# A change to a kernel

A Trainium2 kernel in raw Bass. Each change is traced through the code before it is run; then its result is given, and at the end why.

## The inputs

The reference program's inputs, by name, type and shape:

~~~text
x: float32 [8, 512, 512]
ctx_1024: float32 [8, 512, 512]
g_xattn: float32 [1]
g_ffn: float32 [1]
L0_xattn_Wq: float32 [512, 512]
L0_xattn_bq: float32 [512]
L0_xattn_Wk: float32 [512, 512]
L0_xattn_bk: float32 [512]
L0_xattn_Wv: float32 [512, 512]
L0_xattn_bv: float32 [512]
L0_xattn_Wo: float32 [512, 512]
L0_xattn_bo: float32 [512]
L0_xattn_w1: float32 [64, 3]
L0_xattn_b1: float32 [64]
L0_xattn_w2: float32 [64, 64]
L0_xattn_b2: float32 [64]
L0_xattn_w3: float32 [1, 64]
L0_xattn_b3: float32 [1]
L0_ffn_w1: float32 [2048, 512]
L0_ffn_w2: float32 [512, 2048]
~~~

## The kernel

This version passes the check below. Parts that the changes do not touch are left out, as marked.

~~~python
import math
from contextlib import ExitStack
import concourse.bass as bass
from concourse import mybir
F32 = mybir.dt.float32
F16 = mybir.dt.float16
F8 = mybir.dt.float8e4
ALU = mybir.AluOpType
ACT = mybir.ActivationFunctionType
AX = mybir.AxisListType
P = 128
B, S, D = 8, 512, 512
H, DK = 16, 32
HID = 2048
DH = 64
T = S // P
C = D // P
KC = HID // P
NB = HID // S
G4 = P // DK
EPS = 1e-5
WSCALE = 64.0
QSCALE = 1.0 / math.sqrt(DK)
LOG_T_MIN, LOG_T_MAX = math.log(0.1), math.log(10.0)
SHIFT = 3 * DK
MAGIC = float(3 * 2 ** 22 + 0x6600)
OFFSET = 1536.0
SETS = C * T
A_SETS = 40
A_DENSE = (2,) * (C + T) + (1,) * (T + C)
assert A_SETS + sum(A_DENSE) == H * T
LINKS_NORM, LINKS_W, LINKS_M, LINKS_F = 5 * C, 6, 11, 5 * T
SETUP_STEPS = G4 + 2 + 8
class Turn:
    def __init__(self, step, first):
        self.step, self.first = step, first
    def __add__(self, n):
        return Turn(self.step, self.first + n)
    def __sub__(self, n):
        return Turn(self.step, self.first - n)
    def __mul__(self, n):
        return Turn(self.step * n, self.first * n)
class Waits:
    def __init__(self, eng, stood):
        self.eng, self.stood, self.multiples, self.turn = eng, stood, {}, None
        self.value = eng.alloc_register("wait_value")
    def start_turn(self, turn):
        self.turn, self.fresh = turn, set()
    def wait_ge(self, semaphore, value):
        if not isinstance(value, Turn):
            self.eng.wait_ge(semaphore, value)
            return
        if value.step not in self.fresh:
            if value.step not in self.multiples:
                self.multiples[value.step] = self.eng.alloc_register(f"turn_times_{value.step}")
            self.eng.reg_mul(self.multiples[value.step], self.turn, value.step)
            self.fresh.add(value.step)
        self.eng.reg_add(self.value, self.multiples[value.step], value.first)
        self.eng.wait_ge(semaphore, self.value)
    def stand(self):
        if self.turn is not None and self.fresh:
            self.eng.sem_inc(self.stood, 1)
def bank_uses(has_s, has_p, has_b, has_a):
    def some(stage, count, present=True):
        return [(stage, k) for k in range(count)] if present else []
# ... lines 66 to 79 left out
USES = {-1: bank_uses(False, True, False, False), 0: bank_uses(True, True, False, True),
        1: bank_uses(False, True, True, True), 7: bank_uses(False, False, True, True),
        8: bank_uses(False, False, True, False)}
USES_ALL = len(USES[1])
MM = 4
assert USES_ALL % MM == 0
UNUSED = -(len(USES[-1]) + len(USES[0])) % MM
STARTS = {-1: UNUSED, 0: UNUSED + len(USES[-1]), 1: UNUSED + len(USES[-1]) + len(USES[0])}
STARTS[7] = STARTS[1] + 6 * USES_ALL
STARTS[8] = STARTS[7] + len(USES[7])
def mm_use(i, stage, k=0):
    if isinstance(i, int) and not 1 <= i <= 6:
        n = STARTS[i] + USES[i][stage, k]
        return n % MM, n // MM
    n = STARTS[1] + USES[1][stage, k]
    return n % MM, (i - 1) * (USES_ALL // MM) + n // MM
def nth(b, per, k):
    return (b + 1) * per + k
class Chain:
    def __init__(self, waits, sem, per, b):
        self.waits, self.sem, self.per, self.base, self.n = waits, sem, per, nth(b, per, 0), 0
    def link(self, instruction):
        instruction.then_inc(self.sem, 1)
        self.n += 1
        self.waits.wait_ge(self.sem, self.base + self.n)
    def end(self):
        assert self.n == self.per, (self.n, self.per)
def iterations(eng, waits, body):
    body(-1, 1)
    body(0, 0)
    with eng.Fori(0, 3) as turn:
        waits.start_turn(turn)
        body(Turn(2, 1), 1)
        body(Turn(2, 2), 0)
    waits.turn = None
    body(7, 1)
    body(8, 0)
def stages(i):
    if isinstance(i, int):
        return 0 <= i < B, 1 <= i <= B, i + 1 < B
    return True, True, True
def flamingo_kernel(nc, x, ctxT, g_xattn, g_ffn, WqT, bq, WkT, bk, WvT, bv, WoT, bo,
                    w1T, b1, w2T, b2, w3T, b3, f1T, f2T, out):
    with ExitStack() as ctx:
        def sb(name, shape, dt=F32):
            return ctx.enter_context(nc.sbuf_tensor(name, shape, dt))
        def sem(name):
            return ctx.enter_context(nc.semaphore(name))
# ... lines 128 to 134 left out
        region1 = sb("region1", [P, 2, T * S])
        probs = region1[:, :, :].rearrange("p s (g q) -> p s g q", g=G4)
        wstage = region1
        stage_q = region1[:, 0, :].bitcast(F16).rearrange("p (l g n) -> p l g n", l=2, g=C)
        xin = region1[:, 1, :].rearrange("p (t n) -> p t n", t=T)
        xq = region1[:, 1, :].rearrange("p (t n) -> p t n", t=T)
        hq = region1[:, 1, :]
        region2 = sb("region2", [P, 6, S])
        stage_k = region2[:, 0:4, :].bitcast(F16).rearrange("p s (r n) -> p (s r) n", r=2) \
            .rearrange("p (l g) n -> p l g n", l=2)
        qk32 = region2[:, 4:6, :]
        hT = [region2[:, s:s + 2, :].bitcast(F16).rearrange("p s (k n) -> p (s k) n", n=P) for s in (4, 2)]
        region3 = sb("region3", [P, 2, S])
        part_pos = region3[:, 0, :]
        part_neg = region3[:, 1, :]
        x_split = [r[:, :, :].bitcast(F16).rearrange("p s (l n) -> p s l n", l=2)[:, s, :, :]
                   for r in (region3, sb("x_more", [P, 2, S])) for s in range(2)]
        xqT = region3[:, :, :].bitcast(F16).rearrange("p s (c n) -> p (s c) n", c=2)
        region4 = sb("region4", [P, T * S])
        xT = region4[:, :].bitcast(F16).rearrange("p (l c n) -> p l c n", l=2, c=C)
        yT = xT
        hbuf = [region4[:, :], region1[:, 0, :]]
        etile = sb("etile", [P, 2, S])
        cin = sb("cin", [P, 2, S])
        c_hi = sb("c_hi", [P, C, S], F16)
        c_lo = sb("c_lo", [P, C, S], F16)
        xres = sb("xres", [P, T, D])
        spare = qst[1][:, :, :].bitcast(F32).rearrange("p (s h) n -> p s (h n)", s=2)
# ... lines 163 to 169 left out
        bqk = sb("bqk", [P, 2, C])
# ... lines 171 to 179 left out
        tg_w = sb("tg_w", [P, 1])
# ... lines 181 to 209 left out
        def bank(name):
            return ctx.enter_context(nc.psum_tensor(name, [P, S], F32))
# ... lines 212 to 215 left out
        mm_ps = mm_own + b_ps
# ... lines 217 to 222 left out
        qst_in, kst_in, mrow_in = sem("qst_in"), sem("kst_in"), sem("mrow_in")
# ... lines 224 to 227 left out
        mm_full = [sem(f"mm_full{n}") for n in range(MM)]
        mm_free = [sem(f"mm_free{n}") for n in range(MM)]
        per = {}
        def per_batch(name, events):
            s = sem(name)
            per[name] = (s, events)
            return s
# ... lines 235 to 241 left out
        o_norm = per_batch("o_norm", C)
        y_sum = per_batch("y_sum", C)
        y_hi = per_batch("y_hi", C)
        y_done = per_batch("y_done", C)
        norm_link = per_batch("norm_link", LINKS_NORM)
        res_ready = per_batch("res_ready", 1)
        mv2_done = per_batch("mv2_done", 1)
        var2_eps = per_batch("var2_eps", 1)
        rstd2_done = per_batch("rstd2_done", 1)
        w_link = per_batch("w_link", LINKS_W)
        xq_done = per_batch("xq_done", T)
        p_link = per_batch("p_link", 1)
        v_done = per_batch("v_done", 1)
        mv1_done = per_batch("mv1_done", 1)
        var1_eps = per_batch("var1_eps", 1)
        rstd1_done = per_batch("rstd1_done", 1)
        x_hi_done = per_batch("x_hi_done", T)
        x_lo_done = per_batch("x_lo_done", T)
        c_half = per_batch("c_half", C)
        c_done = per_batch("c_done", C)
        qk_hi_done = per_batch("qk_hi_done", 2 * C)
        qk_lo_done = per_batch("qk_lo_done", 2 * C)
        m_link = per_batch("m_link", LINKS_M)
        feat_done = per_batch("feat_done", 1)
        logt_done = per_batch("logt_done", 1)
        expt_done = per_batch("expt_done", 1)
        inv2t_done = per_batch("inv2t_done", 1)
        f_link = per_batch("f_link", LINKS_F)
        hq_done = per_batch("hq_done", T)
        def slot_of(n):
            return (n % G4) * C + n // G4
        def dense_tiles(point):
            first = A_SETS + sum(A_DENSE[:point])
            return range(first, first + A_DENSE[point])
        def set_tiles(s):
            first = A_SETS * s // SETS
            return {g: first + g for g in range(A_SETS * (s + 1) // SETS - first)}
        block = ctx.enter_context(nc.Block())
        @block.sync
        def _(sp):
            sp_waits = Waits(sp, stood)
            def at(b):
                return b if isinstance(b, int) else sp_waits.turn * b.step + b.first
            def load_x(b):
                if isinstance(b, int) and b == 1:
                    sp_waits.wait_ge(f_tern, 8)
                elif not (isinstance(b, int) and b == 0):
                    sp_waits.wait_ge(set_used, nth(b - 2, SETS, SETS))
                sp.dma_start(xin[:, :, :], x[at(b)].rearrange("(t p) d -> p t d", p=P)).then_inc(x_in, 16)
            def load_c(b, c):
                sp_waits.wait_ge(c_done, nth(b, C, c - 1))
                sp.dma_start(cin[:, c % 2, :], ctxT[at(b), c * P:(c + 1) * P, :]) \
                    .then_inc(c_in[c % 2], 16)
            def load_res(b):
                sp_waits.wait_ge(out_done, (b + 1) * 16 * T)
                sp.dma_start(xres[:, :, :], x[at(b)].rearrange("(t p) d -> p t d", p=P)).then_inc(res_in, 16)
            def stack(b, par):
                for stage, dst, s_in, first in ((stage_k, kst[par], kst_in, 0), (stage_q, qst[par], qst_in, C)):
                    sp_waits.wait_ge(qk_lo_done, nth(b, 2 * C, first + C))
                    for slot, part in enumerate((0, 0, 1) if first == 0 else (0, 1, 0)):
                        for g in range(G4):
                            sp.dma_start(dst[slot * DK:(slot + 1) * DK, g * C:(g + 1) * C, :],
                                         stage[g * DK:(g + 1) * DK, part, :, :]).then_inc(s_in, 16)
# ... lines 305 to 347 left out
            def load_w(n, wT):
                sp.dma_start(w_from[n].rearrange("p (c n) -> p c n", c=C),
                             wT.rearrange("(c p) n -> p c n", p=P)).then_inc(w_in[n], 16)
# ... lines 351 to 374 left out
        SMALL_LOADS = 12 * 16
        @block.gpsimd
        def _(pool):
# ... lines 378 to 394 left out
            def split_c(b, c):
                pool_waits.wait_ge(c_in[c % 2], b * (16 * C // 2) + 16 * (c // 2 + 1))
                pool_waits.stand()
                pool.tensor_copy(c_hi[:, c, :], cin[:, c % 2, :]).then_inc(c_half, 1)
                pool_waits.wait_ge(c_half, nth(b, C, c + 1))
                pool.tensor_tensor(c_lo[:, c, :], cin[:, c % 2, :], c_hi[:, c, :], ALU.subtract).then_inc(c_done, 1)
            def split_y(b, G):
                pool_waits.wait_ge(o_norm, nth(b, C, G + 1))
                pool.tensor_tensor(part_pos, part_pos, part_neg, ALU.add).then_inc(y_sum, 1)
                pool_waits.wait_ge(y_sum, nth(b, C, G + 1))
                pool_waits.stand()
                pool.tensor_copy(yT[:, 0, G, :], part_pos).then_inc(y_hi, 1)
                pool_waits.wait_ge(y_hi, nth(b, C, G + 1))
                pool.tensor_tensor(yT[:, 1, G, :], part_pos, yT[:, 0, G, :], ALU.subtract).then_inc(y_done, 1)
            def inverse_deviation(b, mv, mv_done, with_eps, rstd, done):
                pool_waits.wait_ge(mv_done, nth(b, 1, 1))
                pool_waits.stand()
                pool.tensor_scalar(rstd[:, :], mv[:, :, 1], EPS, None, ALU.add).then_inc(with_eps, 1)
                pool_waits.wait_ge(with_eps, nth(b, 1, 1))
                pool.tensor_tensor(rstd[:, :], rstd[:, :], neg_half[:, :], ALU.pow).then_inc(done, 1)
            def body(i, par):
                has_a, has_b, has_p = stages(i)
                if isinstance(i, int) and i == 0:
                    pool_waits.wait_ge(setup_dve, SETUP_STEPS)
                if has_b:
                    pool_waits.wait_ge(res_in, i * 16)
                    for t in range(T):
                        ins = pool.tensor_tensor(xres[:, t, :], xres[:, t, :], bo_row[:, :], ALU.add)
                    ins.then_inc(res_ready, 1)
                for s in range(SETS):
                    if has_b and s % T == 1 and s > 1:
                        split_y(i - 1, s // T - 1)
                    if has_p and s % T == 0:
                        split_c(i + 1, s // T)
                def split_qk(n):
                    pool_waits.wait_ge(qk_hi_done, nth(i + 1, 2 * C, n + 1))
                    stage = stage_k if n < C else stage_q
                    pool.tensor_tensor(stage[:, 1, n % C, :], qk32[:, n % 2, :], stage[:, 0, n % C, :],
                                       ALU.subtract).then_inc(qk_lo_done, 1)
                def split_x(t):
                    pool_waits.wait_ge(x_hi_done, nth(i + 1, T, t + 1))
                    pool.tensor_tensor(x_split[t][:, 1, :], xin[:, t, :], x_split[t][:, 0, :], ALU.subtract) \
                        .then_inc(x_lo_done, 1)
# ... lines 438 to 441 left out
                        split_y(i - 1, C - 1)
                if has_p:
                    inverse_deviation(i + 1, mv1, mv1_done, var1_eps, rstd1, rstd1_done)
                    for t in range(T):
                        split_x(t)
                if has_b:
                    inverse_deviation(i - 1, mv2, mv2_done, var2_eps, rstd2, rstd2_done)
                if has_p:
                    for n in range(C, 2 * C):
                        split_qk(n)
                    for t in range(T):
                        if isinstance(i, int) and i == -1 and t == 0:
                            pool_waits.wait_ge(small_in, SMALL_LOADS)
                        bank_n, before = mm_use(i, "V", t)
                        pool_waits.wait_ge(mm_free[bank_n], before + 1)
                        ins = pool.tensor_tensor(vbuf[1 - par][:, t, :], vbuf[1 - par][:, t, :], bv_row[:, :], ALU.add)
                        if t == T - 1:
                            ins.then_inc(v_done, 1)
            iterations(pool, pool_waits, body)
        @block.scalar
        def _(act):
            act_waits = Waits(act, stood)
            def weight_hi(n, name):
                act_waits.wait_ge(w_in[name], 16)
                nc.scalar.activation(w_hi[name][:, :, :].rearrange("p c n -> p (c n)"), w_from[name],
                                     ACT.Copy, scale=WSCALE).then_inc(w_hi_done, 1)
            weight_hi(0, "k")
            weight_hi(1, "v")
            act_waits.wait_ge(small_in, SMALL_LOADS)
            nc.scalar.activation(tg[:, :], gates[:, :], ACT.Tanh).then_inc(setup_tanh, 1)
            weight_hi(2, "q")
            weight_hi(3, "o")
            def first_exp(b, k):
                n, t = k // T, k % T
                act_waits.wait_ge(a_max, nth(b, H * T, k + 1))
                act_waits.wait_ge(a_stat, nth(b, H * T, k - 1))
                nc.scalar.activation(etile[:, k % 2, :], a_ps[k % 2][:, :], ACT.Exp,
                                     bias=nmax[:, slot_of(n), t:t + 1], scale=1.0).then_inc(a_exp, 1)
            def second_exp(b, s, g):
                slot = slot_of(G4 * (s // T) + g)
                act_waits.wait_ge(b_full, nth(b, H * T, G4 * s + g + 1))
                if s == 0 and g == 0:
                    act_waits.wait_ge(inv2t_done, nth(b, 1, 1))
                if g == 0:
                    act_waits.wait_ge(set_used, nth(b, SETS, s - 1))
                nc.scalar.activation(probs[:, s % 2, g, :], b_ps[g % 2][:, :], ACT.Exp,
                                     scale=inv2t[:, slot:slot + 1]).then_inc(b_exp, 1)
            def body(i, par):
                has_a, has_b, has_p = stages(i)
                for s in range(SETS):
# ... lines 492 to 496 left out
                    if isinstance(i, int) and i == 0 and s < 8:
                        act_waits.wait_ge(f_in[s % 2], 16 * (s // 2 + 1))
                        nc.scalar.activation(wstage[:, s % 2, :], wstage[:, s % 2, :], ACT.Abs,
                                             accum_out=wabs[:, s // 4, s % 4:s % 4 + 1]).then_inc(f_abs, 1)
                def tiles_a(point):
                    for k in dense_tiles(point) if has_a else ():
                        first_exp(i, k)
                def qk_out(n, stage):
                    kq = 1 if n < C else 0
                    bank_n, before = mm_use(i, stage, n % C)
                    act_waits.wait_ge(mm_full[bank_n], before + 1)
                    if n >= 2:
                        act_waits.wait_ge(qk_lo_done, nth(i + 1, 2 * C, n - 1))
                    nc.scalar.activation(qk32[:, n % 2, :], mm_ps[bank_n][:, :], ACT.Identity,
                                         bias=bqk[:, kq, n % C:n % C + 1],
                                         scale=(1.0 if kq else QSCALE) / WSCALE,
                                         accum_out=qksum[1 - par][:, kq * C + n % C:kq * C + n % C + 1]) \
                        .then_inc(mm_free[bank_n], 1)
                if isinstance(i, int) and i == -1:
                    act_waits.wait_ge(bqk_in, 32)
                for n in range(C):
                    tiles_a(n)
                    if has_p:
                        qk_out(n, "K")
                for t in range(T):
                    tiles_a(C + t)
                    if has_p:
                        bank_n, before = mm_use(i, "V", t)
                        act_waits.wait_ge(mm_full[bank_n], before + 1)
                        nc.scalar.activation(vbuf[1 - par][:, t, :], mm_ps[bank_n][:, :], ACT.Copy,
                                             scale=1.0 / WSCALE).then_inc(mm_free[bank_n], 1)
                for t in range(T):
                    tiles_a(C + T + t)
                for t in range(T) if has_p else ():
                    bank_n, before = mm_use(i, "X", t)
                    act_waits.wait_ge(mm_full[bank_n], before + 1)
                    nc.scalar.activation(xT[:, :, :, t * P:(t + 1) * P].rearrange("p l c n -> p (l c) n"),
                                         mm_16[bank_n], ACT.Copy).then_inc(mm_free[bank_n], 1)
                if isinstance(i, int) and i == -1:
                    act_waits.wait_ge(setup_dve, SETUP_STEPS)
                for n in range(C):
                    tiles_a(C + 2 * T + n)
                    if has_p:
                        qk_out(C + n, "Q")
                    for t in range(1, T, 2) if has_b and n == 1 else ():
                        bank_n, before = mm_use(i, "xq", t)
                        act_waits.wait_ge(mm_full[bank_n], before + 1)
                        nc.scalar.activation(xqT[:, :, t * P:(t + 1) * P], mm_16[bank_n][:, 0:C, :], ACT.Copy,
                                             bias=-OFFSET).then_inc(mm_free[bank_n], 1)
                def mlp(n, hid):
                    bank_n, before = mm_use(i, "M", n + 1)
                    act_waits.wait_ge(mm_full[bank_n], before + 1)
                    nc.scalar.activation(hid[:, :], mm_ps[bank_n][0:DH, 0:H], ACT.Gelu,
                                         bias=b12[:, n:n + 1]).then_inc(mm_free[bank_n], 1)
                def gelus(t):
                    if t >= 2:
                        act_waits.wait_ge(hq_done, nth(i - 1, T, t - 1))
                    if t == 1 and has_p:
                        act_waits.wait_ge(qst_in, (i + 2) * 16 * 3 * G4)
                    for n in range(NB):
                        bank_n, before = mm_use(i, f"up{t}", n)
                        act_waits.wait_ge(mm_full[bank_n], before + 1)
                        nc.scalar.activation(hbuf[t % 2][:, n * S:(n + 1) * S], mm_ps[bank_n][:, :],
                                             ACT.Gelu, scale=xmax[:, 3, t:t + 1]).then_inc(mm_free[bank_n], 1)
                def hidden_out(t):
                    if t == 0 and has_p:
                        act_waits.wait_ge(qk_lo_done, nth(i + 1, 2 * C, 2 * C))
                    if t == 1 and has_p:
                        act_waits.wait_ge(kst_in, (i + 2) * 16 * 3 * G4)
                    bank_n, before = mm_use(i, f"turn{t}", 0)
                    act_waits.wait_ge(mm_full[bank_n], before + 1)
                    nc.scalar.activation(hT[t % 2][:, 0:KC // 2, :], mm_16[bank_n], ACT.Copy, bias=-OFFSET) \
                        .then_inc(mm_free[bank_n], 1)
                if has_b:
                    gelus(0)
                    gelus(1)
                if has_a:
                    bank_n, before = mm_use(i, "M", 0)
                    act_waits.wait_ge(mm_full[bank_n], before + 1)
                    nc.scalar.activation(mrow[:, :], mm_ps[bank_n][0:H * T, 0:P], ACT.Copy) \
                        .then_inc(mm_free[bank_n], 1)
                    mlp(0, hid1)
                for t in range(T):
# ... lines 580 to 585 left out
                if has_a:
                    act_waits.wait_ge(logt_done, nth(i, 1, 1))
                    nc.scalar.activation(expt[:, :], logt[:, :], ACT.Exp, scale=-1.0).then_inc(expt_done, 1)
            iterations(act, act_waits, body)
        @block.vector
        def _(dve):
# ... lines 592 to 598 left out
            def weight_lo(n, name):
                dve_waits.wait_ge(w_hi_done, n + 1)
                vec.scalar_tensor_tensor(out=w_lo[name][:, :, :].rearrange("p c n -> p (c n)"),
                                         in0=w_from[name], scalar=WSCALE,
                                         in1=w_hi[name][:, :, :].rearrange("p c n -> p (c n)"),
                                         op0=ALU.mult, op1=ALU.subtract).then_inc(w_lo_done, 1)
# ... lines 605 to 618 left out
            def row_max(b, k):
                dve_waits.wait_ge(a_full, nth(b, H * T, k + 1))
                vec.tensor_reduce(nmax[:, slot_of(k // T), k % T:k % T + 1], a_ps[k % 2][:, :], AX.X, ALU.max,
                                  negate=True).then_inc(a_max, 1)
            def row_stat(b, k):
                dve_waits.wait_ge(a_exp, nth(b, H * T, k + 1))
                vec.bn_stats(stat[:, slot_of(k // T) * T + k % T, :], etile[:, k % 2, :]).then_inc(a_stat, 1)
            def tile_a(b, k):
                row_max(b, k)
                if k > 0:
                    row_stat(b, k - 1)
            def normalise(b, G, part):
                c = Chain(dve_waits, norm_link, LINKS_NORM, b)
                c.n = 5 * G + (0, 3, 4)[part]
                o, z = oz_ps[G % 2]
                if part == 0:
                    dve_waits.wait_ge(set_used, nth(b, SETS, T * (G + 1)))
                    dve_waits.wait_ge(y_done, nth(b, C, G))
                    c.link(vec.transpose(part_neg, z[:, :]))
                    c.link(vec.tensor_scalar(zinv[:, :], part_neg.rearrange("p (j c) -> p j c", c=DK)[:, :, 0],
                                             1e-30, None, ALU.max))
                    c.link(vec.reciprocal(zinv[:, :], zinv[:, :]))
                elif part == 1:
                    c.link(vec.transpose(part_neg, zinv[:, :].unsqueeze(2).broadcast_to([P, S // DK, DK])))
                else:
                    c.link(vec.scalar_tensor_tensor(out=part_pos, in0=o[:, :], scalar=0.0, in1=part_neg,
                                                    op0=ALU.max, op1=ALU.mult))
                    vec.scalar_tensor_tensor(out=part_neg, in0=o[:, :], scalar=0.0, in1=part_neg,
                                             op0=ALU.min, op1=ALU.mult).then_inc(o_norm, 1)
# ... lines 648 to 662 left out
                                         qkprod[:, :].unsqueeze(1).broadcast_to([P, G4, C]),
                                         qmask[:, :].unsqueeze(2).broadcast_to([P, G4, C]), ALU.mult))
                c.link(vec.tensor_reduce(feat[:, 1, :], nmax[:, :, :], AX.X, ALU.add))
                vec.tensor_reduce(feat[:, 2, :], square.rearrange("p (h t) -> p h t", t=T), AX.X, ALU.add) \
                    .then_inc(feat_done, 1)
                c.end()
            def residual(i, t):
                if t == 0:
                    dve_waits.wait_ge(res_ready, nth(i - 1, 1, 1))
                bank_n, before = mm_use(i, "W", t)
                dve_waits.wait_ge(mm_full[bank_n], before + 1)
                vec.scalar_tensor_tensor(out=xres[:, t, :], in0=mm_ps[bank_n][:, :], scalar=tg_w[:, 0:1],
                                         in1=xres[:, t, :], op0=ALU.mult, op1=ALU.add) \
                    .then_inc(mm_free[bank_n], 1)
            def residual_stat(i, t):
                bank_n, before = mm_use(i, "W", t)
                dve_waits.wait_ge(mm_free[bank_n], before + 1)
                return vec.bn_stats(st6[:, t, :], xres[:, t, :])
            def norm_residual(b, c, has_p):
                dve_waits.wait_ge(mv2_done, nth(b, 1, 1))
                dve_waits.wait_ge(rstd2_done, nth(b, 1, 1))
                if has_p:
                    dve_waits.wait_ge(x_lo_done, nth(b + 2, T, T))
                for t in range(T):
                    ins = vec.tensor_scalar(xq[:, t, :], xres[:, t, :], mv2[:, t, 0:1], rstd2[:, t:t + 1],
                                            ALU.subtract, ALU.mult)
                c.link(ins)
            def quantise_x(b, c):
                c.link(vec.tensor_reduce(xmax[:, 0, :], xq[:, :, :], AX.X, ALU.max, apply_absolute_value=True))
                c.link(vec.tensor_scalar(xmax[:, 0, :], xmax[:, 0, :], EPS, None, ALU.max))
                vec.tensor_scalar(xmax[:, 3, :], xmax[:, 0, :], s1_127[:, 0:1], None, ALU.mult)
                c.link(vec.reciprocal(xmax[:, 1, :], xmax[:, 0, :]))
                c.link(vec.tensor_scalar(xmax[:, 2, :], xmax[:, 1, :], 127.0, None, ALU.mult))
                for t in range(T):
                    vec.tensor_scalar(xq[:, t, :], xq[:, t, :], xmax[:, 2, t:t + 1], MAGIC,
                                      ALU.mult, ALU.add).then_inc(xq_done, 1)
                c.end()
            def norm_x(i, t, has_b):
                b = i + 1
                if t == 0 and has_b:
                    dve_waits.wait_ge(y_done, nth(i - 1, C, C))
                vec.tensor_scalar(x_split[t][:, 0, :], xin[:, t, :], mv1[:, t, 0:1], rstd1[:, t:t + 1],
                                  ALU.subtract, ALU.mult)
                vec.tensor_scalar(xin[:, t, :], xin[:, t, :], mv1[:, t, 0:1], rstd1[:, t:t + 1],
                                  ALU.subtract, ALU.mult).then_inc(x_hi_done, 1)
            def stat_x(b):
                dve_waits.wait_ge(x_in, (b + 1) * 16)
                for t in range(T):
                    ins = vec.bn_stats(st6[:, t, :], xin[:, t, :])
                ins.then_inc(p_link, 1)
                dve_waits.wait_ge(p_link, nth(b, 1, 1))
                dve_waits.stand()
                for t in range(T):
                    ins = vec.bn_aggr(mv1[:, t, :], st6[:, t, :])
                ins.then_inc(mv1_done, 1)
            def qk_hi(i, stage_name, n):
                bank_n, before = mm_use(i, stage_name, n)
                dve_waits.wait_ge(mm_free[bank_n], before + 1)
                stage = stage_q if stage_name == "Q" else stage_k
                vec.tensor_copy(stage[:, 0, n, :], qk32[:, n % 2, :]).then_inc(qk_hi_done, 1)
            def temperature(i):
                bank_n, before = mm_use(i, "M", 3)
                dve_waits.wait_ge(mm_full[bank_n], before + 1)
                vec.tensor_scalar(logt[:, :], mm_ps[bank_n][:, 0:H], b3s[:, 0:1], LOG_T_MAX,
                                  ALU.add, ALU.min).then_inc(mm_free[bank_n], 1)
                dve_waits.wait_ge(mm_free[bank_n], before + 1)
                vec.tensor_scalar(logt[:, :], logt[:, :], LOG_T_MIN, None, ALU.max).then_inc(logt_done, 1)
            def turned_xq(i):
                for t in range(0, T, 2):
                    bank_n, before = mm_use(i, "xq", t)
                    dve_waits.wait_ge(mm_full[bank_n], before + 1)
                    vec.tensor_scalar(xqT[:, :, t * P:(t + 1) * P], mm_16[bank_n][:, 0:C, :], OFFSET, None,
                                      ALU.subtract).then_inc(mm_free[bank_n], 1)
            def scale_h(i, t):
                b = i - 1
                c = Chain(dve_waits, f_link, LINKS_F, b)
                c.n = 5 * t
                for n in range(NB):
                    bank_n, before = mm_use(i, f"up{t}", n)
                    dve_waits.wait_ge(mm_free[bank_n], before + 1)
                    ins = vec.tensor_reduce(hmax[:, n:n + 1], hbuf[t % 2][:, n * S:(n + 1) * S], AX.X, ALU.max,
                             apply_absolute_value=True)
                c.link(ins)
                c.link(vec.tensor_reduce(hsc[:, 0:1], hmax[:, :], AX.X, ALU.max))
                c.link(vec.tensor_scalar(hsc[:, 1:2], hsc[:, 0:1], EPS, None, ALU.max))
                vec.tensor_scalar(out_scale[:, t:t + 1], hsc[:, 1:2], s2_127[:, 0:1], None, ALU.mult)
                c.link(vec.reciprocal(hsc[:, 2:3], hsc[:, 1:2]))
                c.link(vec.tensor_scalar(hsc[:, 3:4], hsc[:, 2:3], 127.0, None, ALU.mult))
            def quantise_h(i, t):
                b = i - 1
                if t > 0:
                    bank_n, before = mm_use(i, f"turn{t - 1}", 1)
                    dve_waits.wait_ge(mm_full[bank_n], before + 1)
                vec.tensor_scalar(hq, hbuf[t % 2], hsc[:, 3:4], MAGIC, ALU.mult, ALU.add).then_inc(hq_done, 1)
            def turned_h(i, t):
                bank_n, before = mm_use(i, f"turn{t}", 1)
                dve_waits.wait_ge(mm_full[bank_n], before + 1)
                vec.tensor_scalar(hT[t % 2][:, KC // 2:KC, :], mm_16[bank_n], OFFSET, None, ALU.subtract) \
                    .then_inc(mm_free[bank_n], 1)
            def result(i, t):
                bank_n, before = mm_use(i, f"down{t}")
                dve_waits.wait_ge(mm_full[bank_n], before + 1)
                vec.scalar_tensor_tensor(out=xres[:, t, :], in0=mm_ps[bank_n][:, :], scalar=out_scale[:, t:t + 1],
                                         in1=xres[:, t, :], op0=ALU.mult, op1=ALU.add) \
                    .then_inc(mm_free[bank_n], 1)
            def ternary_scales():
                dve_waits.wait_ge(f_abs, 8)
                vec.tensor_reduce(wsum[:, :], wabs[:, :, :], AX.X, ALU.add).then_inc(f_sum, 1)
                for n in range(2):
                    bank_n, before = mm_use(0, "S", n)
                    dve_waits.wait_ge(mm_full[bank_n], before + 1)
                    vec.tensor_scalar(wmean[:, n:n + 1], mm_ps[bank_n][:, 0:1], 1.0 / (HID * D), EPS,
                                      ALU.mult, ALU.max).then_inc(mm_free[bank_n], 1)
                for n in range(2):
                    bank_n, before = mm_use(0, "S", n)
                    dve_waits.wait_ge(mm_free[bank_n], before + 1)
                vec.tensor_scalar(whalf[:, 0, :], wmean[:, :], -0.5, None, ALU.mult)
                vec.tensor_scalar(s1_127[:, :], wmean[:, 0:1], 1.0 / 127.0, None, ALU.mult)
# ... lines 781 to 783 left out
            def make_ternary(n):
                dve_waits.wait_ge(f_in[n % 2], 16 * (5 + n // 2))
                w, k = wstage[:, n % 2, :], n // 4
                dst = f1[:, n, :] if n < 4 else f2[:, 4 * (n - 4):4 * (n - 3), :].rearrange("p k n -> p (k n)")
                vec.tensor_scalar(dst, w, whalf[:, 0, k:k + 1], None, ALU.is_lt, saturate=False) \
                    .then_inc(f_sum, 1)
                dve_waits.wait_ge(f_sum, 3 + n)
                vec.scalar_tensor_tensor(out=dst, in0=w, scalar=whalf[:, 1, k:k + 1], in1=dst,
                                         op0=ALU.is_gt, op1=ALU.subtract, saturate=False).then_inc(f_tern, 1)
            def body(i, par):
# ... lines 794 to 807 left out
                    make_ternary(7)
                def tiles_a(point):
                    for k in dense_tiles(point) if has_a else ():
                        tile_a(i, k)
                for n in range(C):
                    tiles_a(n)
                    if has_p:
                        qk_hi(i, "K", n)
                    if has_b and n < 3:
                        normalise(i - 1, C - 1, n)
                if has_p:
                    stat_x(i + 1)
                for t in range(T):
                    tiles_a(C + t)
# ... lines 822 to 827 left out
                if has_p:
                    norm_x(i, T - 1, has_b)
                if has_b:
                    c = Chain(dve_waits, w_link, LINKS_W, i - 1)
                for t in range(T):
                    tiles_a(C + T + t)
                    if has_b:
                        residual(i, t)
                        if t > 0:
                            residual_stat(i, t - 1)
                if has_b:
                    c.link(residual_stat(i, T - 1))
                    dve_waits.stand()
                    for t in range(T):
                        ins = vec.bn_aggr(mv2[:, t, :], st6[:, t, :])
                    ins.then_inc(mv2_done, 1)
                if has_b:
                    norm_residual(i - 1, c, has_p)
                    quantise_x(i - 1, c)
                for n in range(C):
                    tiles_a(C + 2 * T + n)
                    if has_p:
                        qk_hi(i, "Q", n)
                    if has_b and n == 1:
                        turned_xq(i)
                if has_a:
                    row_stat(i, H * T - 1)
                if has_a:
                    features(i, par)
                if has_b:
                    scale_h(i, 0)
                    quantise_h(i, 0)
                for t in range(T):
                    if has_b:
                        if t + 1 < T:
                            scale_h(i, t + 1)
                            quantise_h(i, t + 1)
                        turned_h(i, t)
                        if t > 0:
                            result(i, t - 1)
                    if has_a and t == 1:
                        temperature(i)
                if has_b:
                    result(i, T - 1)
# ... lines 872 to 877 left out
        def _(pe):
            pe_waits = Waits(pe, stood)
            mat = nc.tensor.matmul
            def take(i, stage, k=0):
                bank_n, before = mm_use(i, stage, k)
                if not (isinstance(before, int) and before == 0):
                    pe_waits.wait_ge(mm_free[bank_n], before)
                return bank_n
            def drained(i, stage, k=0):
                bank_n, before = mm_use(i, stage, k)
                pe_waits.wait_ge(mm_free[bank_n], before + 1)
            def split_product(bank_n, left, right, tiles=()):
                tiles = list(tiles)
                if tiles:
                    tiles.pop(0)()
                pairs = [(c, l, r) for c in range(C) for l, r in ((0, 0), (0, 1), (1, 0))]
                for c, l, r in pairs:
                    if tiles and (c, l, r) == pairs[len(pairs) // 2]:
                        tiles.pop(0)()
                    ins = mat(mm_ps[bank_n][:, :], left[l](c), right[r](c),
                              start=(c, l, r) == pairs[0], stop=(c, l, r) == pairs[-1])
                ins.then_inc(mm_full[bank_n], 1)
            def rested(i, has_p, banks):
                for k in range(MM):
                    if mm_ps[mm_use(i, "K" if has_p else "W", k)[0]] in banks:
                        take(i, "K" if has_p else "W", k)
            def score_a(b, par, k):
                slot, t = slot_of(k // T), k % T
                pe_waits.wait_ge(a_exp, nth(b, H * T, k - 1))
                mat(a_ps[k % 2][:, :], qst[par][0:SHIFT, slot, t * P:(t + 1) * P], kst[par][0:SHIFT, slot, :],
                    start=True, stop=True).then_inc(a_full, 1)
            def score_b(b, par, s, g):
                slot, k = slot_of(G4 * (s // T) + g), s % T
                pe_waits.wait_ge(b_exp, nth(b, H * T, G4 * s + g - 1))
                mat(b_ps[g % 2][:, :], kst[par][0:SHIFT + 1, slot, k * P:(k + 1) * P],
                    qst[par][0:SHIFT + 1, slot, :], start=True, stop=True).then_inc(b_full, 1)
# ... lines 914 to 926 left out
            def denominators(s):
                G, k = s // T, s % T
                for g in range(G4):
                    ins = mat(oz_ps[G % 2][1][g * DK:(g + 1) * DK, :], ones32[:, 0:DK], probs[:, s % 2, g, :],
                              start=k == 0, stop=k == T - 1)
                ins.then_inc(set_used, 1)
# ... lines 933 to 960 left out
                def tiles_a(point):
                    return [lambda k=k: score_a(i, par, k) for k in dense_tiles(point)] if has_a else []
                def alone(tiles):
                    for tile in tiles:
                        tile()
# ... lines 966 to 1025 left out
                def up(t):
                    for n in range(NB):
                        bank_n = take(i, f"up{t}", n)
                        pe_waits.stand()
                        for c in range(C):
                            ins = mat(mm_ps[bank_n][:, :], xqT[:, c, t * P:(t + 1) * P],
                                      f1[:, c, n * S:(n + 1) * S], start=c == 0, stop=c == C - 1)
                        ins.then_inc(mm_full[bank_n], 1)
                def turn(t):
                    pe_waits.wait_ge(hq_done, nth(i - 1, T, t + 1))
                    low = hq.bitcast(F16).rearrange("p (n r) -> p r n", r=2)[:, 0, :]
                    for r in range(2):
                        bank_n = take(i, f"turn{t}", r)
                        for c in range(KC // 2):
                            k = r * (KC // 2) + c
                            ins = nc.tensor.transpose(mm_16[bank_n][:, c, :], low[:, k * P:(k + 1) * P],
                                                      ident16[:, :])
                        ins.then_inc(mm_full[bank_n], 1)
                def down(t):
                    drained(i, f"turn{t}", 0)
                    drained(i, f"turn{t}", 1)
                    bank_n = take(i, f"down{t}")
                    pe_waits.stand()
                    for k in range(KC):
                        ins = mat(mm_ps[bank_n][:, :], hT[t % 2][:, k, :], f2[:, k, :], start=k == 0, stop=k == KC - 1)
                    ins.then_inc(mm_full[bank_n], 1)
# ... lines 1052 to 1089 left out
def kernel(x, ctx_1024, g_xattn, g_ffn, L0_xattn_Wq, L0_xattn_bq, L0_xattn_Wk, L0_xattn_bk, L0_xattn_Wv,
# ... lines 1091 to 1095 left out
    def transposed(a):
        return np.ascontiguousarray(np.swapaxes(np.asarray(a), -1, -2))
# ... lines 1098 to 1111 left out
    aps = {n: nc.dram_tensor(f"in_{n}_dram", a.shape, mybir.dt.from_np(a.dtype), kind="ExternalInput").ap()
           for n, a in ins.items()}
    out = nc.dram_tensor("out_0_dram", (B, S, D), F32, kind="ExternalOutput").ap()
# ... lines 1115 to 1118 left out
~~~

## The check

Each version is built for the chip and then run in the instruction-level simulator with its race detector on. The run must end, and the outputs must be finite and agree with the reference within bounds. A version can fail by a data race, a semaphore race, a deadlock, NaN or inf, wrong values, a read of memory that it has not written, or a refusal by the build. The simulator fills memory that was never written with NaN and refuses most reads of bytes that still belong to an earlier tile.

## Change 1, to the kernel above

~~~diff
--- before.py
+++ after.py
@@ -143,7 +143,9 @@
         stage_k = region2[:, 0:4, :].bitcast(F16).rearrange("p s (r n) -> p (s r) n", r=2) \
             .rearrange("p (l g) n -> p l g n", l=2)
         qk32 = region2[:, 4:6, :]
-        hT = [region2[:, s:s + 2, :].bitcast(F16).rearrange("p s (k n) -> p (s k) n", n=P) for s in (4, 2)]
+        hT = [region2[:, 4:6, :].rearrange("p s n -> p (s n)").bitcast(F16).rearrange("p (k n) -> p k n", n=P),
+              region1[:, 0, 0:2 * S].bitcast(F16).rearrange("p (k n) -> p k n", n=P)]
+        attn = region1[:, 0, :].rearrange("p (t n) -> p t n", t=T)
         region3 = sb("region3", [P, 2, S])
         part_pos = region3[:, 0, :]
         part_neg = region3[:, 1, :]
@@ -153,7 +155,7 @@
         region4 = sb("region4", [P, T * S])
         xT = region4[:, :].bitcast(F16).rearrange("p (l c n) -> p l c n", l=2, c=C)
         yT = xT
-        hbuf = [region4[:, :], region1[:, 0, :]]
+        hbuf = [region4[:, :], region2[:, 0:4, :].rearrange("p s n -> p (s n)")]
         etile = sb("etile", [P, 2, S])
         cin = sb("cin", [P, 2, S])
         c_hi = sb("c_hi", [P, C, S], F16)
@@ -245,6 +247,7 @@
         y_done = per_batch("y_done", C)
         norm_link = per_batch("norm_link", LINKS_NORM)
         res_ready = per_batch("res_ready", 1)
+        res_done = per_batch("res_done", T)
         mv2_done = per_batch("mv2_done", 1)
         var2_eps = per_batch("var2_eps", 1)
         rstd2_done = per_batch("rstd2_done", 1)
@@ -259,7 +262,7 @@
         x_lo_done = per_batch("x_lo_done", T)
         c_half = per_batch("c_half", C)
         c_done = per_batch("c_done", C)
-        qk_hi_done = per_batch("qk_hi_done", 2 * C)
+        qk_done = per_batch("qk_done", 2 * C)
         qk_lo_done = per_batch("qk_lo_done", 2 * C)
         m_link = per_batch("m_link", LINKS_M)
         feat_done = per_batch("feat_done", 1)
@@ -421,13 +424,16 @@
                     for t in range(T):
                         ins = pool.tensor_tensor(xres[:, t, :], xres[:, t, :], bo_row[:, :], ALU.add)
                     ins.then_inc(res_ready, 1)
+                    pool_waits.wait_ge(res_ready, nth(i - 1, 1, 1))
                 for s in range(SETS):
                     if has_b and s % T == 1 and s > 1:
                         split_y(i - 1, s // T - 1)
                     if has_p and s % T == 0:
                         split_c(i + 1, s // T)
                 def split_qk(n):
-                    pool_waits.wait_ge(qk_hi_done, nth(i + 1, 2 * C, n + 1))
+                    bank_n, before = mm_use(i, "K" if n < C else "Q", n % C)
+                    pool_waits.wait_ge(qk_done, nth(i + 1, 2 * C, n + 1))
+                    pool_waits.wait_ge(mm_free[bank_n], before + 1)
                     stage = stage_k if n < C else stage_q
                     pool.tensor_tensor(stage[:, 1, n % C, :], qk32[:, n % 2, :], stage[:, 0, n % C, :],
                                        ALU.subtract).then_inc(qk_lo_done, 1)
@@ -445,6 +451,10 @@
                     for t in range(T):
                         split_x(t)
                 if has_b:
+                    for t in range(T):
+                        bank_n, before = mm_use(i, "W", t)
+                        pool_waits.wait_ge(mm_free[bank_n], before + 1)
+                        pool.tensor_tensor(xres[:, t, :], xres[:, t, :], attn[:, t, :], ALU.add).then_inc(res_done, 1)
                     inverse_deviation(i - 1, mv2, mv2_done, var2_eps, rstd2, rstd2_done)
                 if has_p:
                     for n in range(C, 2 * C):
@@ -507,11 +517,14 @@
                     act_waits.wait_ge(mm_full[bank_n], before + 1)
                     if n >= 2:
                         act_waits.wait_ge(qk_lo_done, nth(i + 1, 2 * C, n - 1))
-                    nc.scalar.activation(qk32[:, n % 2, :], mm_ps[bank_n][:, :], ACT.Identity,
-                                         bias=bqk[:, kq, n % C:n % C + 1],
-                                         scale=(1.0 if kq else QSCALE) / WSCALE,
+                    if n == C and has_b:
+                        act_waits.wait_ge(res_done, nth(i - 1, T, T))
+                    bias, scale = bqk[:, kq, n % C:n % C + 1], (1.0 if kq else QSCALE) / WSCALE
+                    nc.scalar.activation(qk32[:, n % 2, :], mm_ps[bank_n][:, :], ACT.Identity, bias=bias, scale=scale,
                                          accum_out=qksum[1 - par][:, kq * C + n % C:kq * C + n % C + 1]) \
-                        .then_inc(mm_free[bank_n], 1)
+                        .then_inc(qk_done, 1)
+                    nc.scalar.activation((stage_k if kq else stage_q)[:, 0, n % C, :], mm_ps[bank_n][:, :],
+                                         ACT.Identity, bias=bias, scale=scale).then_inc(mm_free[bank_n], 1)
                 if isinstance(i, int) and i == -1:
                     act_waits.wait_ge(bqk_in, 32)
                 for n in range(C):
@@ -527,6 +540,11 @@
                                              scale=1.0 / WSCALE).then_inc(mm_free[bank_n], 1)
                 for t in range(T):
                     tiles_a(C + T + t)
+                    if has_b:
+                        bank_n, before = mm_use(i, "W", t)
+                        act_waits.wait_ge(mm_full[bank_n], before + 1)
+                        nc.scalar.activation(attn[:, t, :], mm_ps[bank_n][:, :], ACT.Copy,
+                                             scale=tg_w[:, 0:1]).then_inc(mm_free[bank_n], 1)
                 for t in range(T) if has_p else ():
                     bank_n, before = mm_use(i, "X", t)
                     act_waits.wait_ge(mm_full[bank_n], before + 1)
@@ -552,7 +570,7 @@
                     if t >= 2:
                         act_waits.wait_ge(hq_done, nth(i - 1, T, t - 1))
                     if t == 1 and has_p:
-                        act_waits.wait_ge(qst_in, (i + 2) * 16 * 3 * G4)
+                        act_waits.wait_ge(kst_in, (i + 2) * 16 * 3 * G4)
                     for n in range(NB):
                         bank_n, before = mm_use(i, f"up{t}", n)
                         act_waits.wait_ge(mm_full[bank_n], before + 1)
@@ -562,7 +580,7 @@
                     if t == 0 and has_p:
                         act_waits.wait_ge(qk_lo_done, nth(i + 1, 2 * C, 2 * C))
                     if t == 1 and has_p:
-                        act_waits.wait_ge(kst_in, (i + 2) * 16 * 3 * G4)
+                        act_waits.wait_ge(qst_in, (i + 2) * 16 * 3 * G4)
                     bank_n, before = mm_use(i, f"turn{t}", 0)
                     act_waits.wait_ge(mm_full[bank_n], before + 1)
                     nc.scalar.activation(hT[t % 2][:, 0:KC // 2, :], mm_16[bank_n], ACT.Copy, bias=-OFFSET) \
@@ -666,17 +684,8 @@
                 vec.tensor_reduce(feat[:, 2, :], square.rearrange("p (h t) -> p h t", t=T), AX.X, ALU.add) \
                     .then_inc(feat_done, 1)
                 c.end()
-            def residual(i, t):
-                if t == 0:
-                    dve_waits.wait_ge(res_ready, nth(i - 1, 1, 1))
-                bank_n, before = mm_use(i, "W", t)
-                dve_waits.wait_ge(mm_full[bank_n], before + 1)
-                vec.scalar_tensor_tensor(out=xres[:, t, :], in0=mm_ps[bank_n][:, :], scalar=tg_w[:, 0:1],
-                                         in1=xres[:, t, :], op0=ALU.mult, op1=ALU.add) \
-                    .then_inc(mm_free[bank_n], 1)
             def residual_stat(i, t):
-                bank_n, before = mm_use(i, "W", t)
-                dve_waits.wait_ge(mm_free[bank_n], before + 1)
+                dve_waits.wait_ge(res_done, nth(i - 1, T, t + 1))
                 return vec.bn_stats(st6[:, t, :], xres[:, t, :])
             def norm_residual(b, c, has_p):
                 dve_waits.wait_ge(mv2_done, nth(b, 1, 1))
@@ -715,11 +724,6 @@
                 for t in range(T):
                     ins = vec.bn_aggr(mv1[:, t, :], st6[:, t, :])
                 ins.then_inc(mv1_done, 1)
-            def qk_hi(i, stage_name, n):
-                bank_n, before = mm_use(i, stage_name, n)
-                dve_waits.wait_ge(mm_free[bank_n], before + 1)
-                stage = stage_q if stage_name == "Q" else stage_k
-                vec.tensor_copy(stage[:, 0, n, :], qk32[:, n % 2, :]).then_inc(qk_hi_done, 1)
             def temperature(i):
                 bank_n, before = mm_use(i, "M", 3)
                 dve_waits.wait_ge(mm_full[bank_n], before + 1)
@@ -811,8 +815,6 @@
                         tile_a(i, k)
                 for n in range(C):
                     tiles_a(n)
-                    if has_p:
-                        qk_hi(i, "K", n)
                     if has_b and n < 3:
                         normalise(i - 1, C - 1, n)
                 if has_p:
@@ -831,10 +833,8 @@
                     c = Chain(dve_waits, w_link, LINKS_W, i - 1)
                 for t in range(T):
                     tiles_a(C + T + t)
-                    if has_b:
-                        residual(i, t)
-                        if t > 0:
-                            residual_stat(i, t - 1)
+                    if has_b and t > 0:
+                        residual_stat(i, t - 1)
                 if has_b:
                     c.link(residual_stat(i, T - 1))
                     dve_waits.stand()
@@ -846,8 +846,6 @@
                     quantise_x(i - 1, c)
                 for n in range(C):
                     tiles_a(C + 2 * T + n)
-                    if has_p:
-                        qk_hi(i, "Q", n)
                     if has_b and n == 1:
                         turned_xq(i)
                 if has_a:
~~~

### Trace

1. The diff, hunk by hunk.
 - `hT[1]` moves from region2 slots 2:4 to `region1[:, 0, 0:2 * S]`. New `attn` covers all of `region1[:, 0, :]`.
 - `hbuf[1]` moves from `region1[:, 0, :]` to `region2[:, 0:4, :]`.
 - Semaphore `res_done` (T per batch) is added, and `qk_hi_done` becomes `qk_done` (2C per batch).
 - Pool waits for its own `res_ready`. `split_qk` waits on `qk_done` and `mm_free`. Pool now adds `attn` into `xres`.
 - ACT `qk_out` writes `qk32` and then the fp16 half of the stage, and waits for `res_done` at n == C. ACT also copies the W banks into `attn`.
 - The `kst_in` and `qst_in` waits of `gelus(1)` and `hidden_out(1)` are exchanged.
 - DVE loses `residual` and `qk_hi`, and `residual_stat` waits on `res_done`.

2. Views. `region1[:, 0, 0:1024]` as F16 is 2048 elements, which is 16 x 128, so k = KC = 16. `region2[:, 4:6, :]` flattened gives the same. `attn` is 4 x 512 = 2048 fp32 and fills slot 0. `hbuf[1]` is 4 x 512 = 2048 columns. All shapes fit, and no tensor is added.

3. `attn` shares slot 0 with probs slot 0 and `stage_q`. Can ACT write it while PE still reads probs? W needs all of y, and `normalise` part 0 waits `set_used` at `T * (G + 1)`, which is 16 for G = 3. ACT then waits `mm_full` of W, so the reads are over. `stage_q` is overwritten only after `act_waits.wait_ge(res_done, nth(i - 1, T, T))` at n == C, which is after all four Pool reads of `attn`. Pool's own later `split_qk(4)` write waits for `qk_done` 5. This place closes.

4. Could that wait make a cycle? Pool's adds come after `split_x`, which needs `norm_x`. DVE issues all of `norm_x` before `residual_stat`. The adds need ACT's W copies, which ACT issues before Q. DVE's `residual_stat` needs `res_done`, and Pool's `inverse_deviation` for mv2 follows the adds. No printed edge turns back. The inner PE order is left out.

5. Pool adds: `xres` and `attn` are both SBUF, so Pool is legal; the PSUM read is ACT's, with `scale=tg_w[:, 0:1]` as a [P,1] pointer. `res_ready` is now waited by Pool itself, so bo_row's add is complete before attn's add. DVE `result` on `xres` follows `res_done`. This closes.

6. `qk_out`: the first activation increments `qk_done`, the second `mm_free`. `split_qk` waits for both, so `qk32` and stage part 0 are complete. At n >= 2 ACT waits `qk_lo_done` n-1, which frees `qk32[:, n % 2]`. The counts are 8 per batch. Writing `stage_k` over the earlier `hbuf[1]`: the last reader is `quantise_h(3)`, and ACT's `hidden_out(3)` in the earlier body waited for `turn3`, which needs `hq_done` 4. This closes.

7. `gelus(1)` writes `hbuf[1]` = region2 0:4, the bytes of `stage_k`, and waits `kst_in` at `(i + 2) * 16 * 3 * G4`, so the K stack DMAs are done. For ACT's own write this is the right semaphore. `hidden_out(1)` writes `hT[1]`, the bytes of `stage_q`, after `qst_in`. That is right for ACT as well.

8. `hT[1]` has a second writer, however: DVE's `turned_h(i, 1)` writes `hT[1][:, 8:16, :]`, which is `region1[:, 0, 512:1024]`, that is F16 1024 to 2047 or `stage_q` part 0, g = 2 and 3. Is it after the qst DMAs, which read `stage[g * DK:(g + 1) * DK, part, :, :]`?
 - `turned_h(1)` waits `mm_full` of `turn1` use 1. PE `turn(1)` waits `hq_done` 2.
 - `hq_done` 2 comes from `quantise_h(1)`, after `scale_h(1)`, which waits `mm_free` of `up1`, given by `gelus(1)`.
 - `gelus(1)` formerly waited `qst_in`. It now waits `kst_in` only.
 - The new `qst_in` wait is in `hidden_out(1)`, on ACT, and its `mm_free` is of `turn1` use 0. `turned_h(1)` does not wait for that.
 - `scale_h(2)` precedes `turned_h(1)` on DVE and needs `gelus(2)`. ACT's loop over t is left out, so whether `hidden_out(1)` could precede `gelus(2)` is not shown.

9. A second place does not depend on that loop for `t == 1`. `turned_h(i, 0)` writes `hT[0][:, 8:16, :]`, which is region2 slot 5, i.e. `qk32[:, 1, :]`. Pool's `split_qk(7)` reads `qk32[:, 1, :]` and increments `qk_lo_done` to 8 of the batch.
 - ACT's `hidden_out(0)` waits `qk_lo_done` 2C, but that guards only ACT's half, slot 4.
 - Formerly the DVE chain was: `turned_h(0)` after `quantise_h(1)`, after `gelus(1)`, after `qst_in`; and the qst DMAs are issued only after `qk_lo_done` at `first + C` = 8. That ordered Pool's last read.
 - Now `gelus(1)` waits `kst_in`, whose DMAs need only `qk_lo_done` 4. ACT runs `gelus(0)` and `gelus(1)` before the loop with the hidden outputs, as printed.
 - So the printed chain from `split_qk(7)` to `turned_h(0)` is gone. Middle trip i = 3: Pool may still have `split_qk(6)` or `(7)` outstanding while DVE reaches `turned_h(0)`, as far as semaphores say.

10. Other edges that could order it: `up` takes banks freed by ACT or DVE, not by Pool; `turn` waits `hq_done` and `mm_free`; `xq` needs neither `qst_in` nor `qk_lo_done` 8. `features` (partly left out) concerns batch i, not i+1. Removing `qk_hi(i, "Q", n)` from DVE takes away no wait on Pool: it waited for ACT's `mm_free`, though ACT's own n = 7 waits `qk_lo_done` 6 only. That reaches `split_qk(5)`, not 7. PE and SP lines between are left out, so an extra edge there is not excluded.

11. Could queue order save the qst reads of step 8? SP issues kst before qst, so completion of kst says nothing about qst, which comes later. The Trainium skill's DMA page says completion is not FIFO per issuing engine and that the full semaphore count is what shows data has landed. The old arrangement waited on the later stack; the new one waits on the earlier.

12. Weighing. Shapes, counts, engine access and the `attn` life close. The exchange of the two waits covers ACT's writes but drops the transitive order that DVE's halves of `hT` had through `gelus(1)`: `turned_h(0)` against `split_qk(7)` on region2 slot 5, and `turned_h(1)` against the qst DMA reads of region1 slot 0. Both first arise in body 1, where `has_b` and `has_p` first hold together. Values may still be right by timing, but a race detector judges by order. The forecast is a data race, with the unseen PE and ACT lines as the remaining doubt.

Verdict before the run: it fails with a data race (chance of passing: 22 in 100).

### Result

The version failed with a data race.

~~~text
RaceCondition: Single-core race (core 0)
WRITE(region2) without proper synchronization with prior op READ(region2) which is Pool instruction #108, but this WRITE is only synchronized with Pool instructions through #106.
Prior Instruction I-746 :  PL TensorTensor wait:S[mm_free3]>=R[Pool_wait_value] out=[dt.float16@region1_set+3584:[[8192, 128], [1, 512]]] in=[dt.float32@region2_set+2560:[[3072, 128], [1, 512]], dt.float16@region1_set+1536:[[8192, 128], [1, 512]]] op=AluOpType.subtract  update:S[qk_lo_done]++1
Current Instruction I-4430 : DVE TensorScalarPtr wait:S[mm_full3]>=R[DVE_wait_value] out=[dt.float16@region2_set+5120:[[6144, 128], [1, 1024]]] in=[dt.float16@b_ps1_set:[[1024, 128], [1, 1024]], 1536] op0=AluOpType.subtract reverse0=False op1=AluOpType.bypass reverse1=False apply_transpose=False is_tensor_scalar_addr=False is_scalar_tensor_tensor=False is_tensor_tensor_scan=False negate_second_output=False  update:S[mm_free3]++1
~~~

## Trying a fix

Step 9 found this fault: Pool I-746 is `split_qk(7)`, reading `qk32[:, 1, :]` at fp32 2560, and DVE I-4430 is `turned_h` writing `hT[0]` at fp16 5120, the same byte. Exchanging the waits broke their order. `turned_h` needs its own waits, also for step 8's `qst_in` place.

~~~diff
--- before.py
+++ after.py
@@ -760,4 +760,8 @@
                 vec.tensor_scalar(hq, hbuf[t % 2], hsc[:, 3:4], MAGIC, ALU.mult, ALU.add).then_inc(hq_done, 1)
             def turned_h(i, t):
+                if t == 0 and stages(i)[2]:
+                    dve_waits.wait_ge(qk_lo_done, nth(i + 1, 2 * C, 2 * C))
+                if t == 1 and stages(i)[2]:
+                    dve_waits.wait_ge(qst_in, (i + 2) * 16 * 3 * G4)
                 bank_n, before = mm_use(i, f"turn{t}", 1)
                 dve_waits.wait_ge(mm_full[bank_n], before + 1)
~~~

DVE now waits for all eight Pool splits before its half of `hT[0]`, and for the Q stack before its half of `hT[1]`, with the counts that ACT already uses. `gelus(1)` keeps its `kst_in` wait, so the change's aim stands. Neither wait needs a later DVE result in the printed lines. The remaining risks are two more wait registers on DVE and a later race over the moved buffers in left-out PE or SP lines. Chance of passing: 80 in 100.

The patched version passed the check.

The run confirms that the patched version ends without a race in this check; it was not run on a chip. The `qk_lo_done` wait cures the reported fault. The `qst_in` wait closes the place of step 8, but no run tested it alone. Given up is the overlap of DVE's half of `hT[0]` with Pool's last splits, and of its half of `hT[1]` with the Q stack. The exchanged waits stand.

## Why change 1 failed

The rule, from the message and the code: a DVE write must be ordered after Pool's last read of the same bytes, by a wait of DVE's own or by a chain of waits through other engines that leads to it.

The passing kernel writes the same bytes in `turned_h(0)`, protected indirectly. DVE's `scale_h(1)` waits for `gelus(1)`, which waited `qst_in`, and those DMAs start only after `qk_lo_done` reaches 8 of the batch.

A chip would be exposed too: the Trainium skill's architecture page calls unsynchronised concurrent access by independent engines a real hazard. Whether timing hides it there is not run.

The trace in hindsight. The forecast was right. Step 9 decided it, and step 10's reach of `split_qk(5)`, not 7, holds. Steps 3, 4, 6 and 10 lean partly on left-out PE, DVE or ACT lines; step 10's doubt about an unseen ordering edge is settled by the message. Step 8's suspicion, `turned_h(1)` against the qst DMA reads, is not run as a failure; it hung on the left-out ACT loop, and the patched version closes it with the `qst_in` wait in `turned_h`.

To carry over. When a change moves or exchanges a wait, list every access of any engine that the old wait ordered, also through a chain and also on buffers that did not move, and check that each is still ordered. Here `hT[0]` kept its bytes in region2, and DVE's half of it was ordered only through the old wait.
